# A change to a kernel

A Trainium2 kernel in raw Bass. Each change is traced through the code before it is run; then its result is given, and at the end why.

## The kernel

This version passes the check below. Parts that the changes do not touch are left out, as marked.

~~~python
from contextlib import ExitStack
import concourse.bass as bass
from concourse import mybir
F32 = mybir.dt.float32
I32 = mybir.dt.int32
BF16 = mybir.dt.bfloat16
ALU = mybir.AluOpType
ACT = mybir.ActivationFunctionType
AX_X = mybir.AxisListType.X
P = 128
BANK = 512
NODES = 32768
# ... lines 13 to 28 left out
LOOPS_AT = P - 32
# ... lines 30 to 128 left out
def place_sort(spare, steps):
# ... lines 130 to 133 left out
    for step in walk.walk():
# ... lines 135 to 154 left out
        for _ in range(n):
# ... lines 156 to 164 left out
IMAGES = 32
# ... lines 166 to 170 left out
WGRID = SIDE // WIN
SHIFT = 4
PAD = SIDE + SHIFT
HEADS = 8
HDIM = P // HEADS
PAIRS = WGRID * WGRID // 2
GROUPS = HEADS // 2
VW = 2 * (HDIM + 1)
# ... lines 179 to 183 left out
KM_DONE = 16 * HEADS
SETUP = 14
OUT_SLOTS = 2
NEG = -1.0e9
SCALE = HDIM ** -0.5
EPS_LN = 1e-6
EPS_TOKEN = 1e-5
def attention(nc, x, w_qkv, b_qkv, w_o, b_o, w_gat, att_src, att_dst, edge_index, x2_out, tnT_out, node_rows, sorted_keys):
    with ExitStack() as ctx:
        def sb(name, shape, dt=F32):
            return ctx.enter_context(nc.sbuf_tensor("attn_" + name, shape, dt))
        def ps(name, shape=(P, BANK)):
            return ctx.enter_context(nc.psum_tensor("attn_" + name, list(shape), F32))
        def sem(name):
            return ctx.enter_context(nc.semaphore("attn_" + name))
# ... lines 199 to 202 left out
        wo = sb("wo", [P, P])
        wo_turned = sb("wo_turned", [P, P])
        wfold = sb("wfold", [P, 3 * P])
        bfold = sb("bfold", [P, 4])
        wgat = sb("wgat", [P, NROW])
        wprod = sb("wprod", [P, 2, GDIM])
        bias = sb("bias", [P, 4])
        attv = sb("attv", [P, 2, GDIM])
        ident = sb("ident", [P, P])
        zero = sb("zero", [1, 1])
        minus_half = sb("minus_half", [P, TILES])
        mi = sb("mi", [P, 4, WTOK], I32)
        parity = sb("parity", [P, 1], I32)
        bases = sb("bases", [P, 2])
        masks = sb("masks", [P, 3, WTOK], BF16)
        ones = sb("ones", [P, P], BF16)
        xin = sb("xin", [P, TILES, P])
        normed = sb("normed", [P, TILES, P])
        xres = sb("xres", [P, TILES, P])
        x2 = sb("x2", [P, TILES, P])
        tnT = sb("tnT", [P, TOKENS])
        hrow = sb("hrow", [P, TILES, NROW])
        wmaj = sb("wmaj", [P, WGRID, WGRID, WTOK])
        ywin = [sb(f"ywin{i}", [P, WGRID, WGRID, WTOK]) for i in range(2)]
        obias = sb("obias", [P, P])
        orest = sb("orest", [P, P])
        oparts = [sb(f"oparts{i}", [P, P], BF16) for i in range(3)]
        osplit = sb("osplit", [P, TILES // 2, P], BF16)
        all_ones = sb("all_ones", [P, P], BF16)
        qT = [[sb(f"qT{s}{h}", [P, BANK]) for h in range(2)] for s in range(2)]
        kT = [[sb(f"kT{s}{h}", [P, BANK]) for h in range(2)] for s in range(2)]
        km = [sb(f"km{s}", [P, 2, HEADS // 2, HWIN, WTOK]) for s in range(2)]
        vx = [sb(f"vx{s}", [P, 2 * PAIRS, GROUPS, VW]) for s in range(2)]
        S = [sb(f"S{i}", [P, 2, 2, HEADS // 2, WTOK]) for i in range(RING_S)]
# ... lines 237 to 242 stand in the diff
        nw = [sb(f"nw{i}", [P, 8, TILES]) for i in range(2)]
        score_bank = ps("score", [P, 2, BANK])
        turn_bank = ps("turn", [P, 2, BANK])
        out_bank = ps("out", [P, OUT_SLOTS, BANK])
        misc = [ps("misc0"), ps("misc1")]
        s_w = sem("s_w")
        s_c = sem("s_c")
        s_cv = sem("s_cv")
        s_full = [sem("s_full0"), sem("s_full1")]
        s_free = [sem("s_free0"), sem("s_free1")]
        s_xin = sem("s_xin")
        s_xres = sem("s_xres")
        s_xn = sem("s_xn")
        s_tn = sem("s_tn")
        s_km = [[sem(f"s_km{s}{r}") for r in range(2)] for s in "ab"]
        s_kz = sem("s_kz")
        s_stat = [sem("s_statf"), sem("s_statc")]
        s_sc = sem("s_sc")
        s_mx = sem("s_mx")
        s_sub = sem("s_sub")
        s_exp = sem("s_exp")
        s_pt = sem("s_pt")
# ... lines 265 to 270 stand in the diff
        s_tst = sem("s_tst")
        s_hst = sem("s_hst")
        s_moment = [sem("s_momentf"), sem("s_momentc")]
        s_dev = sem("s_dev")
        s_dst = sem("s_dst")
        s_src = sem("s_src")
        s_keys = sem("s_keys")
        s_loops = sem("s_loops")
        s_sort = sem("s_sort")
        s_upper = sem("s_upper")
        s_store = sem("s_store")
        SLOT_TASKS = [["Av0", "Bv0"],
                      ["Ak1", "Bk1", "Aq1"],
                      ["Bq1", "Av1", "Bv1"],
                      ["FT0", "FT1", "Ao1", "Bo1"],
# ... lines 286 to 292 stand in the diff
        FIRST_STEP, LAST_STEP = -2, IMAGES + 5
        SLOT_US = 7.8
        def spare(slot):
            k, j = divmod(slot, PAIRS)
            n = k + FIRST_STEP
            if n < 0:
                return 3.0 if n == -1 and j > 0 else 0.0
            two = LAG["B"] <= n < IMAGES
            busy = (2.5 if two else 1.5) + 0.8
            busy += (0.7, 0.7, 0.7, 0.7, 3.6, -0.6, -0.9, 1.7)[j]
            return SLOT_US - (0.0 if two else 1.5) - busy
        def mask_of(j, e):
            below, right = j // 2 == WGRID - 1, j % 2 == 1 and e == 1
            return {(False, False): None, (False, True): 0, (True, False): 1, (True, True): 2}[(below, right)]
        turns, turn_tasks, transfers, sort_operations = place_sort(spare, PAIRS)
        def active(what, n):
            return 0 <= n - LAG[what] < IMAGES
        def tasks_of(n, j):
            return [t for t in SLOT_TASKS[j] if active(t, n)] + turn_tasks.get((n - FIRST_STEP) * PAIRS + j, [])
        place = {}
        for n in range(FIRST_STEP, LAST_STEP):
            for j in range(PAIRS):
                for t in tasks_of(n, j):
                    i = len(place)
                    place[t if t[0] == "S" else (t, n - LAG[t])] = (i % 2, i // 2 + 1)
        def where(n, task):
            return place[task if task[0] == "S" else (task, n - LAG[task])]
        def wait_full(eng, task, m):
            b, k = place[task, m]
            eng.wait_ge(s_full[b], k)
        def wait_free(eng, task, m):
            b, k = place[task, m]
            eng.wait_ge(s_free[b], k)
        def later(n, j, slots):
            return (n, j - slots) if j >= slots else (n - 1, j - slots + PAIRS)
        def streams(n):
            return [s for s in "AB" if active(s, n)]
        def span(n):
            on = streams(n)
            return STREAM[on[0]], STREAM[on[-1]] + 1
# ... lines 333 to 338 left out
        def _(sp):
# ... lines 340 to 350 left out
            sp.dma_start(obias[:, :], b_o.rearrange("(o d) -> o d", o=1).to_broadcast([P, P])).then_inc(s_w, 16)
            sp.dma_start(attv[:, 0, :], att_src.rearrange("(o h) e -> o (h e)", o=1).to_broadcast([P, GDIM])).then_inc(s_w, 16)
            sp.dma_start(attv[:, 1, :], att_dst.rearrange("(o h) e -> o (h e)", o=1).to_broadcast([P, GDIM])).then_inc(s_w, 16)
            sp.dma_start(keys[0][:, :].bitcast(I32), edge_index[1, :].rearrange("(p c) -> p c", p=P)).then_inc(s_dst, 16)
            sp.dma_start(keys[1][:, :].bitcast(I32), edge_index[0, :].rearrange("(p c) -> p c", p=P)).then_inc(s_src, 16)
            def own_rows(s, m, h):
                st = STREAM[s]
                wait_free(sp, f"{s}k{h}", m)
                if m > 0:
                    sp.wait_ge(s_sc, (m - 1 + LAG[s]) * PAIRS + 4 * h + 4)
                for head in range(HEADS):
                    lo = head * HDIM
                    sp.dma_start(km[st][lo:lo + HDIM, h, head % (HEADS // 2), :, :].rearrange("p w k -> p (w k)"),
                                 kT[st][h][lo:lo + HDIM, :]).then_inc(s_km[st][h], 16)
# ... lines 365 to 378 left out
            for n in steps:
                for transfer in transfers.pop(n - FIRST_STEP, ()):
                    sorted_part(*transfer)
                for s in streams(n):
                    own_rows(s, n - LAG[s], 1)
                if 0 < n + 2 < IMAGES:
                    load_x(n + 2)
                if active("CZ0", n):
                    m = n - LAG["CZ0"]
                    if m > 0:
                        wait_full(sp, "CZ0", m - 1)
                        wait_full(sp, "CZ1", m - 1)
                    sp.dma_start(xres[:, :, :], x[m].rearrange("(j r) c d -> (r c) j d", j=TILES)).then_inc(s_xres, 16)
                if active("Ak0", n):
                    own_rows("A", n - LAG["Ak0"], 0)
                if active("CH0", n):
                    m = n - LAG["CH0"]
                    wait_free(sp, "CH0", m)
                    sp.dma_start(node_rows[m].rearrange("(j p) d -> p j d", p=P), hrow[:, :, :]).then_inc(s_hst, 16)
                if active("Bk0", n):
                    own_rows("B", n - LAG["Bk0"], 0)
                if active("CZ0", n):
                    m = n - LAG["CZ0"]
                    wait_free(sp, "CZ0", m)
                    wait_free(sp, "CZ1", m)
                    sp.dma_start(x2_out[m].rearrange("(j p) d -> p j d", p=P), x2[:, :, :]).then_inc(s_x2st, 16)
                if active("CT0", n):
                    m = n - LAG["CT0"]
                    wait_free(sp, "CT0", m)
                    wait_free(sp, "CT1", m)
# ... lines 409 to 413 left out
            sp.wait_ge(s_x2st, 16 * IMAGES)
            sp.wait_ge(s_tst, 16 * IMAGES)
            sp.wait_ge(s_hst, 16 * IMAGES)
        @block.gpsimd
        def _(pool):
# ... lines 419 to 429 left out
            for s in range(2):
                pool.memset(vx[s][:, :, :, :].rearrange("p w g c -> p (w g c)"), 0.0).then_inc(s_c, 1)
            pool.wait_ge(s_c, 8)
            for s in range(2):
                pool.memset(vx[s][0:WTOK, :, :, HDIM:HDIM + 1], 1.0).then_inc(s_c, 1)
                pool.memset(vx[s][WTOK:P, :, :, VW - 1:VW], 1.0).then_inc(s_c, 1)
            pool.wait_ge(s_c, 12)
            pool.memset(zero[:, :], 0.0).then_inc(s_kz, 1)
            pool.memset(minus_half[:, :], -0.5).then_inc(s_c, 1)
            for s in range(2):
                pool.memset(km[s][:, :, :, :, :].rearrange("p r h w k -> p (r h w k)"), 0.0).then_inc(s_kz, 1)
            pool.wait_ge(s_c, 13)
            deviations = [0]
            def link(ins):
                ins.then_inc(s_dev, 1)
                deviations[0] += 1
                pool.wait_ge(s_dev, deviations[0])
            def deviation(k, m):
                v, half, y, h, shift, gap, square, total = (nw[k][:, i, :] for i in range(8))
                eps = (EPS_LN, EPS_TOKEN)[k]
                (mean0, sum0), (mean1, sum1) = ((st6[k][:, :, 3 * i + 1], st6[k][:, :, 3 * i + 2]) for i in range(2))
                pool.wait_ge(s_moment[k], m + 1)
                pool.tensor_tensor(shift, mean0, mean1, ALU.add)
                pool.tensor_tensor(total, sum0, sum1, ALU.add)
                link(pool.tensor_tensor(gap, mean0, mean1, ALU.subtract))
                pool.tensor_scalar(total, total, 1.0 / P, eps, ALU.mult, ALU.add)
                link(pool.tensor_tensor(square, gap, gap, ALU.mult))
                link(pool.tensor_scalar(square, square, 0.25, None, ALU.mult))
                link(pool.tensor_tensor(v, total, square, ALU.add))
                pool.tensor_scalar(half, v, -0.5, None, ALU.mult)
                link(pool.tensor_scalar(shift, shift, -0.5, None, ALU.mult))
                link(pool.tensor_tensor(y, v, minus_half[:, :], ALU.pow))
                link(pool.tensor_tensor(h, y, y, ALU.mult))
                link(pool.tensor_tensor(h, h, half, ALU.mult))
# ... lines 464 to 474 stand in the diff
            act.wait_ge(s_c, 13)
            act.wait_ge(s_fold, 1)
            act.activation(wo_turned[:, :], turn_bank[:, 0, 0:P], ACT.Copy).then_inc(s_fold, 1)
            act.activation(bfold[:, 3:4], turn_bank[:, 0, P:P + 1], ACT.Identity, bias=bias[:, 3:4]).then_inc(s_fold, 1)
            act.wait_ge(s_fold, 4)
            act.activation(wfold[:, :], turn_bank[:, 1, 0:3 * P], ACT.Copy).then_inc(s_fold, 1)
            for c in range(3):
                act.activation(bfold[:, c:c + 1], turn_bank[:, 1, 3 * P + c:3 * P + c + 1], ACT.Identity,
                               bias=bias[:, c:c + 1]).then_inc(s_fold, 1)
            act.wait_ge(s_fold, 8)
            def take(n, task):
                b, k = where(n, task)
                act.wait_ge(s_full[b], k)
                return misc[b], s_free[b]
            def queries_or_keys(n, task):
                st, h, m = STREAM[task[0]], int(task[2]), n - LAG[task]
                t, free = take(n, task)
                if m > 0:
                    if task[1] == "q":
                        act.wait_ge(s_sc, (m - 1 + LAG[task[0]]) * PAIRS + 4 * h + 4)
                    else:
                        act.wait_ge(s_km[st][h], KM_DONE * m)
                dst, col = ((qT, 0), (kT, 1))[task[1] == "k"]
                act.activation(dst[st][h][:, :], t[:, :], ACT.Identity, bias=(bias, bfold)[st][:, col:col + 1]).then_inc(free, 1)
            def values(n, task):
                st, h, m = STREAM[task[0]], int(task[2]), n - LAG[task]
                t, free = take(n, task)
                if m > 0:
                    act.wait_ge(s_pv, (n - 1) * PAIRS + 4 * h + 4)
                w = slice(PAIRS * h, PAIRS * h + PAIRS)
                src = t[:, :].rearrange("p (w g d) -> p w g d", w=PAIRS, g=GROUPS)
                act.activation(vx[st][0:WTOK, w, :, 0:HDIM], src[0:WTOK], ACT.Copy)
                act.activation(vx[st][WTOK:P, w, :, HDIM + 1:VW - 1], src[WTOK:P], ACT.Copy).then_inc(free, 1)
            def attended(n, task):
                m, h = n - LAG[task], int(task[2])
# ... lines 510 to 512 left out
                if task[0] == "B" and m > 0:
                    wait_full(act, "CZ0", m - 1)
                    wait_full(act, "CZ1", m - 1)
                for a in range(2):
# ... lines 517 to 525 left out
                    for lower in range(2):
                        rows, to = (slice(0, SHIFT), slice(SHIFT, WIN)) if lower == 0 else (slice(SHIFT, WIN), slice(0, SHIFT))
                        window = ywin[m % 2][:, (2 * h + a - 1 + lower) % WGRID, :, :].rearrange("p b (h c) -> p b h c", h=WIN)[:, :, to, :]
                        part = t[:, a * 256:(a + 1) * 256].rearrange("p (b h c) -> p b h c", b=WGRID, h=WIN)[:, :, rows, :]
                        act.activation(window[:, :, :, 0:SHIFT], part[:, :, :, SHIFT:WIN], ACT.Copy)
                        act.activation(window[:, 0:WGRID - 1, :, SHIFT:WIN], part[:, 1:WGRID, :, 0:SHIFT], ACT.Copy)
                        last = act.activation(window[:, WGRID - 1, :, SHIFT:WIN], part[:, 0, :, 0:SHIFT], ACT.Copy)
                last.then_inc(free, 1)
            def result(n, task):
                m, i = n - LAG[task], int(task[2])
# ... lines 536 to 540 left out
                act.activation(x2[:, 4 * i:4 * i + 4, :].rearrange("p j d -> p (j d)"), t[:, :], ACT.Copy).then_inc(free, 1)
            def tokens(n, task):
                m, i = n - LAG[task], int(task[2])
# ... lines 544 to 547 left out
                act.activation(tnT[:, i * BANK:(i + 1) * BANK], t[:, :], ACT.Copy).then_inc(free, 1)
            def features(n, task):
                m = n - LAG[task]
# ... lines 551 to 553 left out
                act.activation(hrow[:, :, :], t[:, 0:TILES * NROW].rearrange("p (j e) -> p j e", e=NROW), ACT.Copy
                               ).then_inc(free, 1)
            def image(n, task):
                i = int(task[2])
                t, free = take(n, task)
                for a in range(2):
                    src = t[:, a * 256:(a + 1) * 256].rearrange("p (h b c) -> p h b c", h=WIN, b=WGRID)
                    out = wmaj[:, 2 * i + a, :, :].rearrange("p b (h c) -> p h b c", h=WIN)
                    last = act.activation(out, src, ACT.Copy)
                last.then_inc(free, 1)
            def turned(n, task):
                index, q = map(int, task[1:].split("."))
                turn = turns[index]
                t, free = take(n, task)
                if turn.part == U:
                    out = upper[1 - turn.at]
                else:
                    first = turn.part * HALF + q * BANK
                    out = keys[1 - turn.at][:, first:first + BANK]
                for (src, factor), (dst, _) in zip(signs(turn.kind, t[:, 0:turn.width]), signs(turn.kind, out)):
                    last = act.activation(dst, src, ACT.Copy, scale=factor)
                last.then_inc(free, 1)
            def normalise(k, src, tiles):
                for j in tiles:
                    last = act.activation(normed[:, j, :], src[:, j, :], ACT.Identity, bias=nw[k][:, 4, j:j + 1],
                                          scale=nw[k][:, 2, j:j + 1])
                return last
            def head_normalised(n, tiles):
                m = n + 1
                act.wait_ge(s_stat[0], m + 1)
                if 0 <= n - 1 - LAG["CT0"] < IMAGES:
                    for t in ("CT0", "CT1"):
                        wait_full(act, t, n - 1 - LAG[t])
                normalise(0, xin, tiles).then_inc(s_xn, 1)
            def tail_normalised(n, tiles):
                m = n - LAG["CT0"]
                act.wait_ge(s_stat[1], m + 1)
                if active("FT0", n):
                    for t in ("FT0", "FT1"):
                        wait_full(act, t, n - LAG[t])
                elif m > 0:
                    for t in ("CT0", "CT1"):
                        wait_full(act, t, m - 1)
                normalise(1, x2, tiles).then_inc(s_tn, 1)
# ... lines 598 to 603 stand in the diff
                    if streams(k):
                        act.wait_ge(s_sub, k * PAIRS + i + 1)
                        lo, hi = span(k)
                        t = S[i % RING_S][:, :, lo:hi, :, :].rearrange("p a s h k -> p a (s h k)")
                        act.activation(t, t, ACT.Exp, scale=SCALE).then_inc(s_exp, 1)
                    k, i = later(n, j, 2)
                    if streams(k):
                        act.wait_ge(s_pt, k * PAIRS + i + 1)
                        if k > 0 or i >= 2:
                            act.wait_ge(s_pv, k * PAIRS + i - 1)
# ... lines 614 to 619 stand in the diff
                        head_normalised(n, range(TILES // 2, TILES))
                    if j == 5 and active("CT0", n):
                        tail_normalised(n, range(TILES // 2, TILES))
                    for task in tasks_of(n, j):
                        if task[0] == "S":
                            turned(n, task)
                        elif task[:2] in KINDS:
                            KINDS[task[:2]](n, task)
                    if j == 3 and active("CT0", n):
                        tail_normalised(n, range(0, TILES // 2))
        @block.tensor
        def _(pe):
            pe.wait_ge(s_w, 16 * 8)
            pe.wait_ge(s_c, 13)
            pe.transpose(turn_bank[:, 0, 0:P], wo[:, :], ident[:, :])
            pe.matmul(turn_bank[:, 0, P:P + 1], wo[:, :], bias[:, 2:3], start=True, stop=True).then_inc(s_fold, 1)
            pe.wait_ge(s_fold, 3)
            pe.matmul(turn_bank[:, 1, 0:3 * P], wo_turned[:, :], wqkv[:, :], start=True, stop=True)
            for c in range(3):
                last = pe.matmul(turn_bank[:, 1, 3 * P + c:3 * P + c + 1], wqkv[:, c * P:(c + 1) * P], bfold[:, 3:4],
                                 start=True, stop=True)
            last.then_inc(s_fold, 1)
            pe.wait_ge(s_fold, 8)
            def take(n, task):
                b, k = where(n, task)
                if k > 1:
                    pe.wait_ge(s_free[b], k - 1)
                return misc[b]
            def wait_source(s, m):
                for i in range(2):
                    wait_free(pe, f"FT{i}" if s == "A" else f"Ao{i}", m)
            def source(s, m):
                return wmaj if s == "A" else ywin[m % 2]
            def queries_or_keys(n, task):
                s, h, m = task[0], int(task[2]), n - LAG[task]
# ... lines 655 to 659 left out
            def values(n, task):
                s, h, m = task[0], int(task[2]), n - LAG[task]
# ... lines 662 to 664 left out
                wv = w[:, 2 * P:3 * P].rearrange("p (g e d) -> p e g d", g=GROUPS, e=2)
                for i in range(PAIRS):
                    a, b = divmod(PAIRS * h + i, WGRID)
# ... lines 668 to 670 left out
            def attended(n, task):
                st, h = STREAM[task[0]], int(task[2])
                t = take(n, task)
                k = n - LAG[task] + LAG[task[0]]
                pe.wait_ge(s_nrm, (k * PAIRS + 4 * h + 4) // OUT_SLOTS)
                for i in range(PAIRS // 2):
                    last = pe.transpose(t[:, i * P:(i + 1) * P], att[h][:, i, st, :], ident[:, :])
                return last
            def result(n, task):
                m, i = n - LAG[task], int(task[2])
# ... lines 681 to 691 left out
            def tiles(n, task):
                i, m = int(task[2]), n - LAG[task]
# ... lines 694 to 698 left out
            def graph_features(n, task):
                m = n - LAG[task]
# ... lines 701 to 716 left out
                return last
            KINDS = {"Aq": queries_or_keys, "Ak": queries_or_keys, "Bq": queries_or_keys, "Bk": queries_or_keys,
                     "Av": values, "Bv": values, "Ao": attended, "Bo": attended,
                     "CT": tiles, "FT": tiles, "CZ": result, "CH": graph_features}
            def scores(n, s, j):
                st, m, h = STREAM[s], n - LAG[s], j // 4
                if j % 4 == 0:
                    wait_free(pe, f"{s}q{h}", m)
                    pe.wait_ge(s_km[st][h], KM_DONE * (m + 1))
                halves = [slice(a * P // 2, (a + 1) * P // 2) for a in range(2)]
                out = [score_bank[e * WTOK:(e + 1) * WTOK, a, st * BANK // 2:(st + 1) * BANK // 2] for e in range(2) for a in range(2)]
                mask = [mask_of(j, e) if s == "B" else None for e in range(2)]
                for e in range(2):
                    w = (2 * j + e) % PAIRS
                    for a in range(2):
                        last = pe.matmul(out[2 * e + a], qT[st][h][halves[a], w * WTOK:(w + 1) * WTOK],
                                         km[st][halves[a], h, :, w, :], start=True, stop=mask[e] is None)
                for e in range(2):
                    if mask[e] is not None:
                        for a in range(2):
                            last = pe.matmul(out[2 * e + a], ones[halves[a], halves[a]],
                                             masks[halves[a], mask[e], :].unsqueeze(1).to_broadcast([P // 2, HEADS // 2, WTOK]),
                                             start=False, stop=True)
                return last
            def turn(n, j):
                pe.wait_ge(s_exp, n * PAIRS + j + 1)
                if n * PAIRS + j > 0:
                    pe.wait_ge(s_pte, n * PAIRS + j)
                for s in streams(n):
                    st = STREAM[s]
                    for g in range(GROUPS):
                        a, h = divmod(2 * g, HEADS // 2)
                        src = S[j % RING_S][:, a, st, h:h + 2, :].rearrange("p h k -> p (h k)")
                        last = pe.transpose(turn_bank[:, st, g * P:(g + 1) * P], src, ident[:, :])
# ... lines 751 to 757 stand in the diff
                    if j % 4 == 0:
                        wait_free(pe, f"{s}v{j // 4}", m)
                    for g in range(GROUPS):
                        for e in range(2):
                            c = st * GROUPS * VW + g * VW
                            last = pe.matmul(out_bank[e * WTOK:(e + 1) * WTOK, j % OUT_SLOTS, c:c + VW],
                                             pT[j % 2][:, st, g, e * WTOK:(e + 1) * WTOK], vx[st][:, 2 * j + e, g, :],
                                             start=True, stop=True)
                last.then_inc(s_pv, 1)
            for n in steps:
                if n == LAG["B"]:
                    pe.wait_ge(s_cv, SETUP)
                for j in range(PAIRS):
                    if streams(n):
                        if n * PAIRS + j > 0:
                            pe.wait_ge(s_sub, n * PAIRS + j)
                        for s in streams(n):
                            last = scores(n, s, j)
                        last.then_inc(s_sc, 1)
                    k, i = later(n, j, 2)
                    if streams(k):
                        turn(k, i)
                    k, i = later(n, j, 3)
                    if streams(k):
                        weigh(k, i)
                    for task in tasks_of(n, j):
                        kind = turned if task[0] == "S" else KINDS[task[:2]]
                        kind(n, task).then_inc(s_full[where(n, task)[0]], 1)
        @block.vector
        def _(dve):
            dve.wait_ge(s_c, 6)
            cv = [0]
            def link(ins):
                ins.then_inc(s_cv, 1)
# ... lines 792 to 813 left out
            for i in range(3):
                row = slice(32 * i, 32 * i + 1)
                last = dve.tensor_copy(osplit[row, :, :], oparts[i][row, :].unsqueeze(1).to_broadcast([1, TILES // 2, P]))
# ... lines 817 to 825 left out
            def make_keys():
                dst, src = keys[0][:, :].bitcast(I32), keys[1][:, :].bitcast(I32)
                dve.wait_ge(s_dst, 16)
                dve.wait_ge(s_src, 16)
                dve.tensor_tensor(src, dst, src, ALU.bitwise_xor).then_inc(s_keys, 1)
                dve.wait_ge(s_keys, 1)
                for h in range(2):
                    for c in range(2):
                        part, k = dst[:, h * HALF + c:(h + 1) * HALF:2], h ^ c
                        dve.tensor_scalar(part, part, bases[:, k:k + 1], None, ALU.add).then_inc(s_keys, 1)
                dve.wait_ge(s_keys, 5)
                for h in range(2):
                    part = slice(h * HALF, (h + 1) * HALF)
                    dve.scalar_tensor_tensor(out=src[:, part], in0=dst[:, part], scalar=NODE_BITS, in1=src[:, part],
# ... lines 840 to 850 left out
            def sorting():
# ... lines 852 to 862 left out
                for step in walk.walk():
                    if walk.operations(step)[0] and walk.count:
                        dve.wait_ge(s_sort, walk.count)
                    if step[0] == "rows":
                        _, bit, level = step
# ... lines 868 to 876 left out
                                turned, kept = (first, second) if u else (second, first)
                                yield smaller(low, turned, kept, -1.0).then_inc(s_sort, 1)
                                yield larger(high, turned, kept, -1.0).then_inc(s_sort, 1)
                    elif step[0] == "compare":
                        _, part, bit, falling = step
                        first, second = pairs(lying(part, walk.at[part]), bit)
                        low, high = pairs(lying(part, 1 - walk.at[part]), bit)
                        if falling:
                            low, high = high, low
                        yield smaller(low, first, second).then_inc(s_sort, 1)
                        yield larger(high, first, second).then_inc(s_sort, 1)
                    elif step[0] == "take":
                        t = [t for t in turns[:walk.turns] if t.part == step[1]][-1]
                        for b in range(2):
                            in_bank = [place[name][1] for name in t.tasks if place[name][0] == b]
                            if in_bank:
                                dve.wait_ge(s_free[b], max(in_bank))
                    elif step[0] == "join":
                        lo = LOOPS_AT
                        last = lying(B, walk.at[B])[lo:P, :]
                        yield smaller(lying(B, 1 - walk.at[B])[lo:P, :], last, loops[lo:P, :]).then_inc(s_sort, 1)
                        yield larger(loops[lo:P, :], last, loops[lo:P, :]).then_inc(s_sort, 1)
                    elif step[0] == "cross":
                        a, b = lying(A, walk.at[A]), lying(B, walk.at[B])
                        low, high = lying(A, 1 - walk.at[A]), lying(B, 1 - walk.at[B])
                        if step[1]:
                            lo = LOOPS_AT
                            yield smaller(low[0:lo, :], a[0:lo, :], b[0:lo, :]).then_inc(s_sort, 1)
                            yield smaller(low[lo:P, :], a[lo:P, :], high[lo:P, :]).then_inc(s_sort, 1)
                            yield larger(high[0:lo, :], a[0:lo, :], b[0:lo, :]).then_inc(s_sort, 1)
                            dve.wait_ge(s_sort, walk.count + 2)
                            yield larger(high[lo:P, :], a[lo:P, :], high[lo:P, :]).then_inc(s_sort, 1)
                        else:
                            yield smaller(low, a, b).then_inc(s_sort, 1)
# ... lines 911 to 931 stand in the diff
                scores = score_bank[:, :, lo * BANK // 2:hi * BANK // 2].rearrange("p a (g k) -> p a g k", k=WTOK)
                top = mx[:, j, :, lo:hi, :].rearrange("p a s h -> p a (s h)")
                dve.wait_ge(s_sc, k + 1)
                if k >= RING_S:
                    dve.wait_ge(s_pt, k + 1 - RING_S)
                dve.tensor_reduce(top, scores, AX_X, ALU.max).then_inc(s_mx, 1)
                dve.wait_ge(s_mx, k + 1)
                dve.tensor_tensor(S[j % RING_S][:, :, lo:hi, :, :].rearrange("p a s h k -> p a (s h) k"), scores,
                                  top.unsqueeze(3).to_broadcast([P, 2, (hi - lo) * HEADS // 2, WTOK]), ALU.subtract).then_inc(s_sub, 1)
            for n in steps:
                for j in range(PAIRS):
                    if streams(n):
                        less_maximum(n, j)
                    sorts = sort_operations.get((n - FIRST_STEP) * PAIRS + j, 0)
                    k, i = later(n, j, 3)
                    if streams(k) and i % OUT_SLOTS == OUT_SLOTS - 1:
# ... lines 948 to 954 stand in the diff
                    if n == -1 and j == 0:
                        make_keys()
                        sort = sorting()
                    for _ in range(sorts):
                        next(sort)
                    if j == 7 and active("CZ0", n):
                        for i in range(2):
                            wait_free(dve, f"CZ{i}", n - LAG["CZ0"])
                        statistics(1, x2, range(TILES), n - LAG["CZ0"])
            for _ in sort:
                pass
CHUNKS = 64
TC = ROWS // CHUNKS
HC = EDGES // P // CHUNKS
EXPERTS = 4
HIDDEN = 256
HB = HIDDEN // P
UNIT = NODES // CHUNKS
UTILES = UNIT // P
LOW = -1.0e38
HI = NODES // P
MCH, LCH, ACH = 0, GHEADS, 2 * GHEADS
WIDE = 8
RING = 2 * WIDE
CONSTANTS = 9
EH = GDIM // GHEADS
VCH = NROW - LCH
def edges(nc, sorted_keys, node_rows, edge_index, tnT, W1, b1, W2, b2, state_rows, expert_out, endi):
    with ExitStack() as ctx:
        def sb(name, shape, dt=F32):
            return ctx.enter_context(nc.sbuf_tensor("edge_" + name, shape, dt))
        def ps(name):
            return ctx.enter_context(nc.psum_tensor("edge_" + name, [P, BANK], F32))
        def sem(name):
            return ctx.enter_context(nc.semaphore("edge_" + name))
        key = [sb(f"key{b}", [P, 2, TC], I32) for b in range(2)]
        dst = sb("dst", [P, 2, TC], I32)
        low = sb("low", [P, TC], I32)
        node = sb("node", [P, TC], I32)
        src = [sb(f"src{b}", [P, TC], I32) for b in range(2)]
        start = [sb(f"start{b}", [P, TC]) for b in range(2)]
        keep = [sb(f"keep{b}", [P, TC]) for b in range(2)]
# ... lines 997 to 1106 left out
        def _(dve):
# ... lines 1108 to 1124 left out
            def decode(b, i, at):
# ... lines 1126 to 1131 left out
                link(dve.tensor_scalar(dst[:, :, :], key[b][:, :, :], NODE_BITS, None, ALU.logical_shift_right), at)
                dve.tensor_tensor(start[b][:, :], dst[:, 0, :], dst[:, 1, :], ALU.not_equal)
                dve.tensor_scalar(low[:, :], key[b][:, 1, :], NODES - 1, None, ALU.bitwise_and)
                link(dve.tensor_scalar(node[:, :], dst[:, 1, :], float(KEY_BASE), None, ALU.subtract), at)
# ... lines 1136 to 1146 left out
            def math(b, i, at):
# ... lines 1148 to 1160 left out
                link(dve.tensor_tensor(adm[:, :, :], by_head(g[:, :, G2:]), start[b][:, :].unsqueeze(1).to_broadcast(bc), ALU.mult), at)
# ... lines 1162 to 1172 left out
                dve.scalar_tensor_tensor(out=w[:, 0], in0=w[:, 0], scalar=0.0, in1=neg[b][:, :].unsqueeze(1).to_broadcast(bc),
# ... lines 1174 to 1178 left out
                link(dve.tensor_tensor(msg[:, :, :, :], g[:, :, 0:GDIM].rearrange("p t (h e) -> p h e t", h=GHEADS),
                                       we.unsqueeze(2).to_broadcast([P, GHEADS, GDIM // GHEADS, TC]), ALU.mult), at)
# ... lines 1181 to 1186 left out
            def counts(b, i, at):
# ... lines 1188 to 1194 left out
                for t in range(0, HC, WIDE):
# ... lines 1196 to 1198 left out
                    dve.tensor_tensor(oh[:, r:r + WIDE, :, :].rearrange("p t k n -> p (t k) n"),
                                      iota.unsqueeze(1).to_broadcast([P, 3 * WIDE, P]),
                                      dlf[:, t:t + WIDE, :].rearrange("p t k -> p (t k)").unsqueeze(2).to_broadcast([P, 3 * WIDE, P]),
# ... lines 1202 to 1204 left out
            def split_bias():
# ... lines 1206 to 1218 left out
                for k in range(3):
                    row = slice(32 * k, 32 * k + 1)
# ... lines 1221 to 1229 left out
            def end_rows():
                step(dve.tensor_scalar(nost[:, :], fmin[:, :], 0.0, LOW, ALU.is_lt, ALU.mult))
                step(dve.tensor_copy(x3[:, 2, :], nost[:, :].to_broadcast([P, VCH])))
# ... lines 1233 to 1248 left out
            def carried(o):
                dve.tensor_copy(x3[:, 0, 0:GHEADS], o[:, TC, MCH:LCH])
                dve.tensor_copy(x3[:, 0, GHEADS:].rearrange("p (h e) -> p h e", e=EH), o[:, TC, MCH:LCH].unsqueeze(2).to_broadcast([P, GHEADS, EH]))
# ... lines 1252 to 1267 left out
                step(dve.tensor_copy(mo[:, GHEADS:].rearrange("p (h e) -> p h e", e=EH), old[:, MCH:LCH].unsqueeze(2).to_broadcast([P, GHEADS, EH])))
# ... lines 1269 to 1299 left out
        def _(sp):
# ... lines 1301 to 1314 left out
            sp.dma_start(b2r[:, :], b2.rearrange("(o e) d -> o (e d)", o=1).to_broadcast([P, EXPERTS * P])).then_inc(s_w, 16)
# ... lines 1316 to 1340 left out
        def _(pool):
# ... lines 1342 to 1374 left out
        def _(act):
            act.wait_ge(s_w, 64)
            def body(b, i):
# ... lines 1378 to 1386 left out
                act.activation(yo[b][:, :, :].rearrange("p t d -> p (t d)"), ybank[:, :, :].rearrange("p t d -> p (t d)"),
                               ACT.Copy).then_inc(s_y, 1)
# ... lines 1389 to 1397 left out
        def _(pe):
# ... lines 1399 to 1439 left out
def combine(nc, state_rows, ix, expert_out, x2_rows, b_gat, gamma, beta, out):
# ... lines 1441 to 1445 left out
    assert sum(SIZES) == IMAGES
    with ExitStack() as ctx:
        def sb(name, shape, dt=F32):
            return ctx.enter_context(nc.sbuf_tensor("comb_" + name, shape, dt))
        def sem(name):
            return ctx.enter_context(nc.semaphore("comb_" + name))
# ... lines 1452 to 1490 left out
        def _(sp):
            for k, v in enumerate((b_gat, gamma, beta)):
                sp.dma_start(par[:, k, :], v.rearrange("(o e) -> o e", o=1).to_broadcast([P, GDIM])).then_inc(s_in, 16)
# ... lines 1494 to 1499 left out
            for m in range(IMAGES):
                sp.wait_ge(s_res, m + 1)
                sp.dma_start(out[m].rearrange("(j p) d -> p j d", p=P), res[m % BUFS][:, :, :]).then_inc(s_st[m % BUFS], 16)
                if m + BUFS < IMAGES:
                    load(m + BUFS)
            for b in range(BUFS):
                sp.wait_ge(s_st[b], 16 * len(range(b, IMAGES, BUFS)))
        @block.scalar
        def _(act):
# ... lines 1509 to 1513 left out
        def _(pe):
            pe.wait_ge(s_ident, 2)
            for m in range(IMAGES):
# ... lines 1517 to 1527 left out
        def _(pool):
# ... lines 1529 to 1540 left out
        def _(dve):
# ... lines 1542 to 1547 left out
            def gates(k):
                N = SIZES[k] * TILES
                rows = [sum(SIZES[i] for i in range(k + 1) if i % 2 == k % 2) * TILES]
                def by_token(t, n=GDIM):
                    return t.unsqueeze(2).to_broadcast([P, N, n])
                def by_feature(x):
                    return par[:, x, :].unsqueeze(1).to_broadcast([P, N, GDIM])
# ... lines 1555 to 1557 left out
                link(dve.reciprocal(l[:, 0:N, :], l[:, 0:N, :]))
                link(dve.tensor_tensor(agg[:, 0:N, :, :], srow[k % 2][:, 0:N, ACH:].rearrange("p t (h e) -> p t h e", e=EH),
                                       l[:, 0:N, :].unsqueeze(3).to_broadcast([P, N, GHEADS, EH]), ALU.mult))
# ... lines 1561 to 1593 left out
                link(dve.reciprocal(mx[:, 0:N], mx[:, 0:N]))
                link(dve.tensor_tensor(share[:, 0:N, :], gate[:, 0:N, :], by_token(mx[:, 0:N], EXPERTS), ALU.mult))
            def weigh(k, m):
# ... lines 1597 to 1600 left out
                dve.tensor_tensor(parts, parts, share[:, at:at + TILES, :].unsqueeze(3).to_broadcast([P, TILES, EXPERTS, P]),
# ... lines 1602 to 1616 left out
            for m in range(IMAGES - 2, IMAGES):
                result(m)
def window_attention_graph_experts(nc, x, w_qkv, b_qkv, w_o, b_o, w_gat, att_src, att_dst, b_gat,
# ... lines 1620 to 1623 left out
    x2_rows = dram("x2_rows", (IMAGES, TOKENS, P))
    tokens_t = dram("tokens_t", (IMAGES, P, TOKENS))
    node_rows = dram("node_rows", (IMAGES, TOKENS, NROW))
    state_rows = dram("state_rows", (SORTED + P, NROW))
    expert_out = dram("expert_out", (IMAGES, TOKENS // UNIT, UNIT, EXPERTS * P))
# ... lines 1629 to 1636 left out
def kernel(**inputs):
# ... lines 1638 to 1646 left out
    out = nc.dram_tensor("out", (IMAGES, TOKENS, P), F32, kind="ExternalOutput").ap()
# ... lines 1648 to 1650 left out
~~~

## The check

Each version is built for the chip and then run in the instruction-level simulator with its race detector on. The run must end, and the outputs must be finite and agree with the reference within bounds. A version can fail by a data race, a semaphore race, a deadlock, NaN or inf, wrong values, a read of memory that it has not written, or a refusal by the build. The simulator fills memory that was never written with NaN and refuses most reads of bytes that still belong to an earlier tile.

## Change 1, to the kernel above

~~~diff
--- before.py
+++ after.py
@@ -237,6 +237,7 @@
         mx = sb("mx", [P, PAIRS, 2, 2, HEADS // 2])
         pT = [sb(f"pT{i}", [P, 2, GROUPS, P]) for i in range(2)]
         att = [sb(f"att{h}", [P, PAIRS // 2, 2, P]) for h in range(2)]
+        oraw = [sb(f"oraw{i}", [P, OUT_SLOTS, 2 * GROUPS * VW]) for i in range(2)]
         rsum = [sb(f"rsum{i}", [P, OUT_SLOTS, 2 * HEADS]) for i in range(2)]
         attB = sb("attB", [P, SIDE, SIDE])
         st6 = [sb(f"st6{i}", [P, TILES, 6]) for i in range(2)]
@@ -265,6 +266,7 @@
         s_pte = sem("s_pte")
         s_pv = sem("s_pv")
         s_recip = sem("s_recip")
+        s_oc = sem("s_oc")
         s_fold = sem("s_fold")
         s_nrm = sem("s_nrm")
         s_x2st = sem("s_x2st")
@@ -286,7 +288,7 @@
                       ["Ak0", "Aq0"],
                       ["CH0", "CZ0"],
                       ["Bk0", "Bq0", "CZ1"],
-                      ["Ao0", "Bo0", "CT0", "CT1"]]
+                      ["CT0", "CT1", "Ao0", "Bo0"]]
         LAG = {"Av0": 0, "Bv0": 2, "Ak1": 0, "Bk1": 2, "Aq1": 0, "Bq1": 2, "Av1": 0, "Bv1": 2,
                "FT0": -1, "FT1": -1, "Ao1": 1, "Bo1": 3, "Ak0": -1, "Aq0": -1, "CH0": 5,
                "Bk0": 1, "Bq0": 1, "CZ0": 3, "CZ1": 3, "Ao0": 0, "Bo0": 2, "CT0": 4, "CT1": 4, "A": 0, "B": 2}
@@ -464,11 +466,29 @@
                 link(pool.tensor_scalar(h, h, 1.5, None, ALU.add))
                 link(pool.tensor_tensor(y, y, h, ALU.mult))
                 pool.tensor_tensor(shift, shift, y, ALU.mult).then_inc(s_stat[k], 1)
+            def normalised_output(n, j):
+                lo, hi = span(n)
+                k = (n * PAIRS + j) // OUT_SLOTS
+                pool.wait_ge(s_oc, k + 1)
+                pool.wait_ge(s_recip, k + 1)
+                if j % 4 == 0:
+                    for s in streams(n):
+                        if n - LAG[s] > 0:
+                            wait_full(pool, f"{s}o{j // 4}", n - LAG[s] - 1)
+                o = oraw[k % 2][:, :, lo * GROUPS * VW:hi * GROUPS * VW].rearrange("p j (h d) -> p j h d", d=HDIM + 1)
+                r = rsum[k % 2][:, :, lo * HEADS:hi * HEADS]
+                dst = att[j // 4][:, j % 4:j % 4 + OUT_SLOTS, lo:hi, :].rearrange("p j s (h d) -> p j (s h) d", h=HEADS)
+                pool.tensor_tensor(dst, o[:, :, :, 0:HDIM], r.unsqueeze(3).to_broadcast([P, OUT_SLOTS, (hi - lo) * HEADS, HDIM]),
+                                   ALU.mult).then_inc(s_nrm, 1)
             for n in steps:
-                if 0 <= n + 2 < IMAGES:
-                    deviation(0, n + 2)
-                if active("CZ0", n):
-                    deviation(1, n - LAG["CZ0"])
+                for j in range(PAIRS):
+                    k, i = later(n, j, 3)
+                    if streams(k) and i % OUT_SLOTS == OUT_SLOTS - 1:
+                        normalised_output(k, i + 1 - OUT_SLOTS)
+                    if j == 4 and 0 <= n + 2 < IMAGES:
+                        deviation(0, n + 2)
+                    if j == 7 and active("CZ0", n):
+                        deviation(1, n - LAG["CZ0"])
         @block.scalar
         def _(act):
             act.wait_ge(s_w, 16 * 8)
@@ -598,6 +618,14 @@
             KINDS = {"Aq": queries_or_keys, "Ak": queries_or_keys, "Bq": queries_or_keys, "Bk": queries_or_keys,
                      "Av": values, "Bv": values, "Ao": attended, "Bo": attended,
                      "CZ": result, "CT": tokens, "FT": image, "CH": features}
+            def outputs(n, j):
+                lo, hi = span(n)
+                k = (n * PAIRS + j) // OUT_SLOTS
+                act.wait_ge(s_pv, n * PAIRS + j + OUT_SLOTS)
+                if k >= 2:
+                    act.wait_ge(s_nrm, k - 1)
+                own = slice(lo * GROUPS * VW, hi * GROUPS * VW)
+                act.activation(oraw[k % 2][:, :, own], out_bank[:, :, own], ACT.Copy).then_inc(s_oc, 1)
             for n in steps:
                 for j in range(PAIRS):
                     k, i = later(n, j, 1)
@@ -614,6 +642,9 @@
                         lo, hi = span(k)
                         act.activation(pT[i % 2][:, lo:hi, :, :].rearrange("p s g q -> p (s g q)"),
                                        turn_bank[:, lo:hi, :].rearrange("p s c -> p (s c)"), ACT.Copy).then_inc(s_pte, 1)
+                    k, i = later(n, j, 3)
+                    if streams(k) and i % OUT_SLOTS == OUT_SLOTS - 1:
+                        outputs(k, i + 1 - OUT_SLOTS)
                     if j == 1 and active("FT0", n):
                         head_normalised(n, range(0, TILES // 2))
                     if j == 2 and active("FT0", n):
@@ -751,7 +782,8 @@
                 last.then_inc(s_pt, 1)
             def weigh(n, j):
                 if j % OUT_SLOTS == 0 and n * PAIRS + j > 0:
-                    pe.wait_ge(s_nrm, (n * PAIRS + j) // OUT_SLOTS)
+                    pe.wait_ge(s_oc, (n * PAIRS + j) // OUT_SLOTS)
+                    pe.wait_ge(s_recip, (n * PAIRS + j) // OUT_SLOTS)
                 pe.wait_ge(s_pte, n * PAIRS + j + 1)
                 for s in streams(n):
                     st, m = STREAM[s], n - LAG[s]
@@ -911,21 +943,14 @@
                             yield larger(high, a, b).then_inc(s_sort, 1)
                     elif step[0] == "upper":
                         dve.wait_ge(s_upper, 32)
-            def normalised_output(n, j):
+            def row_sums(n, j):
                 dve.wait_ge(s_pv, n * PAIRS + j + OUT_SLOTS)
                 lo, hi = span(n)
                 k = (n * PAIRS + j) // OUT_SLOTS
                 o = out_bank[:, :, lo * GROUPS * VW:hi * GROUPS * VW].rearrange("p j (h d) -> p j h d", d=HDIM + 1)
-                r = rsum[k % 2][:, :, lo * HEADS:hi * HEADS]
-                if j % 4 == 0:
-                    for s in streams(n):
-                        if n - LAG[s] > 0:
-                            wait_full(dve, f"{s}o{j // 4}", n - LAG[s] - 1)
-                dve.reciprocal(r, o[:, :, :, HDIM]).then_inc(s_recip, 1)
-                dve.wait_ge(s_recip, k + 1)
-                dst = att[j // 4][:, j % 4:j % 4 + OUT_SLOTS, lo:hi, :].rearrange("p j s (h d) -> p j (s h) d", h=HEADS)
-                dve.tensor_tensor(dst, o[:, :, :, 0:HDIM], r.unsqueeze(3).to_broadcast([P, OUT_SLOTS, (hi - lo) * HEADS, HDIM]),
-                                  ALU.mult).then_inc(s_nrm, 1)
+                if k >= 2:
+                    dve.wait_ge(s_nrm, k - 1)
+                dve.reciprocal(rsum[k % 2][:, :, lo * HEADS:hi * HEADS], o[:, :, :, HDIM]).then_inc(s_recip, 1)
             def less_maximum(n, j):
                 k = n * PAIRS + j
                 lo, hi = span(n)
@@ -948,7 +973,7 @@
                         for _ in range(sorts // 2):
                             next(sort)
                         sorts -= sorts // 2
-                        normalised_output(k, i + 1 - OUT_SLOTS)
+                        row_sums(k, i + 1 - OUT_SLOTS)
                     if j == 4 and 0 <= n + 2 < IMAGES:
                         dve.wait_ge(s_xin, 16 * (n + 2) + 16)
                         statistics(0, xin, range(TILES), n + 2)
~~~

### Trace

1. The hunks, in order.
- New SBUF pair `oraw[i]`, shape [P, 2, 2·GROUPS·VW], fp32.
- New semaphore `s_oc`.
- Slot 7 is reordered to `CT0, CT1, Ao0, Bo0`. This touches `place`, the `misc` banks, `s_full` and `s_free`.
- GpSimd gains `normalised_output`: it reads `oraw` and `rsum`, writes `att`, waits on `s_oc`, `s_recip` and `s_full`, and increments `s_nrm`. The `deviation` calls move into the j loop, at j == 4 and j == 7.
- ScalarE gains `outputs`: it reads `out_bank`, writes `oraw`, waits on `s_pv` and `s_nrm`, and increments `s_oc`.
- `outputs` is called at lag 3, for odd i.
- PE `weigh` waits on `s_oc` and `s_recip` instead of `s_nrm`.
- VectorE keeps only the reciprocal, as `row_sums`. It loses `wait_full`, `wait_ge(s_recip, k + 1)` and the multiply, and gains `wait_ge(s_nrm, k - 1)`.
- The VectorE call site is renamed.

2. Sizes. HEADS = 8, HDIM = 16, GROUPS = 4, VW = 34. `att` has PAIRS // 2 rows indexed by j % 4, and slots run j = 0..7, so PAIRS = 8. An `oraw` tile holds 2 × 272 × 4 = 2176 bytes per partition, and the pair 4352. Several shapes are left out, so the SBUF total cannot be formed. `out_bank` is [P, 2, 512] fp32, one 2 KiB bank per slot.

3. Operands. GpSimd's `tensor_tensor` reads `oraw` and `rsum` and writes `att`, all SBUF, which is legal for an engine without PSUM access. For lo, hi = 0, 1, `own` is 0:136, which is 8 heads × 17 columns. For 0, 2 it is 0:272, or 16 × 17. The patterns match the removed VectorE ones and have three free dims. ScalarE reading fp32 PSUM is allowed.

4. First reads. Does GpSimd read `oraw` columns that nobody wrote? Writer and reader both use `span(n)` with the same n and the same `k % 2`. With n = 0 and 1 both use 0:136, with n = 2..31 both use 0:272, and with n = 32 and 33 both use 136:272. `pool.wait_ge(s_oc, k + 1)` puts the read after the copy, and `pool.wait_ge(s_recip, k + 1)` puts it after the reciprocal. ScalarE copies only columns that `weigh` wrote, `c:c + VW` with `c = st*136 + g*34`, on both partition halves.

5. Counts. `streams(n)` is non-empty for n = 0..33, so k = (8n + j)/2 runs 0..135 without a gap. Slot (0,4) gives `later` = (0,1), j = 0, k = 0. Slot (0,6) gives k = 1, slot (1,0) gives (0,5) and k = 2, and slot (1,2) gives k = 3. The last is slot (34,2), with k = 135. Each of `s_oc`, `s_recip` and `s_nrm` has a single incrementing engine and rises once per k, so each waited value names one instruction.

6. Reuse of `oraw` and `rsum`. At k = 2 ScalarE rewrites `oraw[0]` after `act.wait_ge(s_nrm, 1)`, which is GpSimd's multiply of k = 0. VectorE has the same wait before it rewrites `rsum[0]`. At k = 135 both wait for 134, the multiply of k = 133. These two waits close the write-after-read.

7. PE rewriting `out_bank`. `weigh(0,2)` waits for `s_oc ≥ 1` and `s_recip ≥ 1`, which are both readers of k = 0. `weigh(0,3)` follows on the same queue behind those waits. Both readers wait for `s_pv ≥ n*PAIRS + j + OUT_SLOTS`, which is 2 for k = 0. TensorE is ordered against each reader in both directions.

8. The two readers against each other. Before the change only VectorE read `out_bank`. Now, for k = 0:
- ScalarE runs `act.wait_ge(s_pv, 2)`, then `act.activation(oraw[0][:, :, own], out_bank[:, :, own], ACT.Copy)`.
- VectorE runs `dve.wait_ge(s_pv, 2)`, then `dve.reciprocal(rsum[0]..., o[:, :, :, HDIM])`, with `o` a view of `out_bank`.

Both cover both banks and all 128 partitions. Does anything order them? `row_sums` has no wait on `s_oc`, and `outputs` has no wait on `s_recip`.

9. An indirect order at slot (0,4)? ScalarE's earlier waits in that slot are `s_sub ≥ 4`, `s_pt ≥ 3` and `s_pv ≥ 1`. `s_sub ≥ 4` is VectorE's subtract of slot (0,3), issued before `row_sums`, so it says nothing about the reciprocal. VectorE's earlier waits are `s_sc ≥ 5`, `s_pt` and `s_mx`. `scores(0,4)` precedes `turn` and `weigh(0,1)` on PE, and none of them waits on `s_oc`. The first waiters on `s_oc` are GpSimd and `weigh(0,2)`, both downstream of the two reads. For k ≥ 2 the common `s_nrm ≥ k - 1` concerns pair k − 2 only.

10. Consequence. The Trainium skill, "PSUM — Partial Sum Buffer", states that two engines on one bank and quadrant at the same time raise `PSUM_COLLISION`. It includes a ScalarE read against a VectorE read, whether the columns are the same or disjoint. The same increment of `s_pv` releases both engines, so the pair is unordered at every k from 0 to 135. This is a PSUM bank conflict.

11. `att`. GpSimd keeps the `wait_full(pool, f"{s}o{j // 4}", n - LAG[s] - 1)` that VectorE had. For n = 1, j = 0 it waits on `Ao0` of image 0, at slot (0,7). For j = 4 it waits on `Ao1` of image n − 1, at slot (n,3), and GpSimd stands at (n+1,0). PE's `attended` waits for `s_nrm ≥ (8k + 4h + 4)/2`, which is 2 for `Ao0` of image 0 and comes from slot (0,6). That precedes (0,7), so no cycle forms.

12. Slot 7 reorder. Every engine takes order, bank and count from the same `place` and `tasks_of`. PE's `take` waits for `s_free[b] ≥ k - 1`, and ScalarE frees in the same order. `CT` needs `tail_normalised` from slots 3 and 5, both earlier. The waits inside `tiles` and `tokens` are left out.

13. GpSimd's order. `deviation(0, n + 2)` at j == 4 waits on `s_moment[0]` from VectorE's `statistics` in the same slot, and `deviation(1)` likewise at j == 7. VectorE's `s_nrm ≥ k - 1` refers to a GpSimd instruction four slots earlier, ahead of the `s_moment` waits for statistics that VectorE has still to issue, so those waits close no cycle with it. `head_normalised(n)` needs `s_stat[0] ≥ n + 2`, produced in step n − 1. The multiply touches no `nw` bytes, and the deviations touch no `att`. The printed waits all point backwards.

14. Weighing. The SBUF hand-offs, the counts, the shapes and the wait graph all close on quoted lines. The SBUF total is unknown and grows by 4352 bytes. The one fault shown is the unordered ScalarE copy and VectorE reciprocal on both banks of `out_bank`, first met at slot (0,4) with k = 0. The missing order holds on every schedule. Both accesses are reads, so the values themselves may come out right and the result depends on the conflict being reported. The forecast is a failure by PSUM bank conflict.

Verdict before the run: it fails with a data race (chance of passing: 22 in 100).

### Result

The version failed with a data race.

~~~text
PsumBankConflict: PSUM bank conflict (core 0): DVE READ(attn_out) and the earlier Activation READ(attn_out) both use PSUM bank 4, partitions 0-31, and nothing orders them: the earlier instruction is Activation instruction #46 and engine DVE is only synchronized with Activation instructions through #39.
Prior Instruction I-4064 : ACT Activation wait:S[attn_s_pv]>=2 out=[dt.float32@attn_oraw0_set:[[544, 128], [272, 2], [1, 136]]] in=[dt.float32@attn_out_set:[[1024, 128], [512, 2], [1, 136]], 0, 1, 0] func=ActivationFunctionType.Copy  update:S[attn_s_oc]++1
Current Instruction I-27840 : DVE Reciprocal wait:S[attn_s_pv]>=2 out=[dt.float32@attn_rsum0_set:[[32, 128], [16, 2], [1, 8]]] in=[dt.float32@attn_out_set+16:[[1024, 128], [512, 2], [17, 8]]]  update:S[attn_s_recip]++1
~~~

## Trying a fix

Step 8 of the trace found this fault. At k = 0, Activation #46 copies attn_out and DVE I-27840 inverts its sums in bank 4; both wait only for attn_s_pv>=2. DVE knows Activation through #39. A wait for s_oc in row_sums supplies the order.

~~~diff
--- before.py
+++ after.py
@@ -948,4 +948,5 @@
                 lo, hi = span(n)
                 k = (n * PAIRS + j) // OUT_SLOTS
+                dve.wait_ge(s_oc, k + 1)
                 o = out_bank[:, :, lo * GROUPS * VW:hi * GROUPS * VW].rearrange("p j (h d) -> p j h d", d=HDIM + 1)
                 if k >= 2:
~~~

The reciprocal of pair k now follows its copy, and the copy of k + 1 follows that reciprocal through weigh's s_recip wait and s_pv. The new wait adds no printed cycle: outputs runs in the same slot and needs only earlier subtracts, TensorE work and s_nrm of pair k - 2. No space is added. A later fault hidden by the stop at k = 0 is the remaining risk, in left-out lines or the moved GpSimd work. Chance of passing: 88 in 100.

The patched version passed the check.

The run confirms that `dve.wait_ge(s_oc, k + 1)` cures the conflict and brings no deadlock in the check; the patched version was not run on a chip. It gives up the overlap of copy and reciprocal on `out_bank`, and leaves the `s_pv` wait redundant. The forecast's "needs only" is false: `outputs` also stands behind earlier ScalarE waits such as `act.wait_ge(s_stat[0], m + 1)`. The opposite order, a wait for `s_recip` in `outputs`, would also keep the two reads apart; it was not run.

## Why change 1 failed

The Trainium skill, "PSUM — Partial Sum Buffer", gives the rule: two engines on one bank and quadrant at once raise `PSUM_COLLISION`, reads against reads included, and colliding readers mostly get wrong data. A chip would meet this whenever the two reads touch one bank and quadrant at the same time (not run).

Before the change VectorE was the only reader of `out_bank`, and `weigh` waited on `s_nrm` before TensorE wrote it again.

The trace in hindsight. Steps 8 to 10 decided it.

The first result settles step 14's doubt whether a read against a read is reported. It also shows that the SBUF total left open in step 2 fits, since that version was built and run. Step 2 inferred PAIRS = 8 because its inputs are left out. Step 12 stood on the left-out waits in `tiles` and `tokens`; the patched version keeps that slot order and passed. Step 14 goes too far in saying that the wait graph closes on quoted lines, since those waits are not printed. Step 14's "values themselves may come out right" holds on a chip only if the reads do not overlap.

To carry over. When a change moves part of a PSUM evacuation to a second engine, list every engine that reads each bank and look for a wait, or a chain of waits, between any two readers that share a bank and quadrant. Waiting on the same producer semaphore orders each reader against TensorE, not against the other.
